# A change to a kernel

A Trainium2 kernel in raw Bass. Each change is traced through the code before it is run; then its result is given, and at the end why.

## The inputs

From the reference program:

~~~python
kernel_name = 'mk_vit_tower_postln_d4_tok_img768_r4_2fa9ba'
~~~

The reference program's inputs, by name, type and shape:

~~~text
x: float32 [64, 3, 96, 96]
L0_tok_W_proj: float32 [192, 768]
L0_tok_b_proj: float32 [192]
L0_attn_W_up: float32 [192, 576]
L0_attn_conv_w: float32 [288, 1, 4]
L0_attn_conv_b: float32 [288]
L0_attn_Wq: float32 [288, 288]
L0_attn_Wk: float32 [288, 288]
L0_attn_Wv: float32 [288, 288]
L0_attn_Wi: float32 [864, 8]
L0_attn_bi: float32 [8]
L0_attn_Wf: float32 [864, 8]
L0_attn_bf: float32 [8]
L0_attn_norm_w: float32 [288]
L0_attn_skip: float32 []
L0_attn_W_down: float32 [288, 192]
L0_ffn_w_in: float32 [1024, 192]
L0_ffn_g_in: float32 [192]
L0_ffn_w_out: float32 [192, 512]
L0_ffn_g_out: float32 [512]
L1_attn_w_qkv: float32 [576, 192]
L1_attn_b_qkv: float32 [576]
L1_attn_w_proj: float32 [192, 192]
L1_attn_b_proj: float32 [192]
L1_attn_projection: float32 [64, 16]
L1_ffn_ln1_g: float32 [192]
L1_ffn_ln1_b: float32 [192]
L1_ffn_qkv_w: float32 [192, 576]
L1_ffn_qkv_b: float32 [576]
L1_ffn_proj_w: float32 [192, 192]
L1_ffn_proj_b: float32 [192]
L1_ffn_ln2_g: float32 [192]
L1_ffn_ln2_b: float32 [192]
L1_ffn_gate_w: float32 [192, 8]
L1_ffn_w1: float32 [8, 192, 768]
L1_ffn_b1: float32 [8, 768]
L1_ffn_w2: float32 [8, 768, 192]
L1_ffn_b2: float32 [8, 192]
L2_attn_W_mem: float32 [192, 204]
L2_attn_conv_k: float32 [4, 1, 204]
L2_attn_W_q: float32 [192, 768]
L2_attn_theta_d_raw: float32 [1, 1, 12, 16, 4]
L2_attn_decay_slopes: float32 [12]
L2_attn_score_scale: float32 [12]
L2_attn_tanh_scale: float32 [12]
L2_attn_W_re: float32 [12, 16, 96]
L2_attn_W_im: float32 [12, 16, 96]
L2_attn_norm_scale: float32 [1, 1, 12, 16]
L2_attn_gate_W: float32 [192, 12]
L2_attn_gate_b: float32 [12]
L2_attn_skip_down_W: float32 [192, 48]
L2_attn_skip_up_W: float32 [48, 1152]
L2_attn_highway_scale: float32 [1, 1, 12, 1]
L2_attn_out_W: float32 [576, 192]
L2_ffn_gate_w: float32 [16, 192]
L2_ffn_shared_wg: float32 [2, 192, 768]
L2_ffn_shared_wu: float32 [2, 192, 768]
L2_ffn_shared_wd: float32 [2, 768, 192]
L2_ffn_wg: float32 [16, 192, 768]
L2_ffn_wu: float32 [16, 192, 768]
L2_ffn_wd: float32 [16, 768, 192]
L3_attn_w_in: float32 [576, 192]
L3_attn_w_out: float32 [192, 192]
L3_ffn_router_w: float32 [192, 8]
L3_ffn_wi: float32 [8, 192, 768]
L3_ffn_wo: float32 [8, 768, 192]
~~~

## The kernel

This version passes the check below. Parts that the changes do not touch are left out, as marked.

~~~python
from contextlib import ExitStack
import concourse.bass as bass
from concourse import mybir
F32 = mybir.dt.float32
BF16 = mybir.dt.bfloat16
ALU = mybir.AluOpType
ACT = mybir.ActivationFunctionType
AX = mybir.AxisListType.X
AXY = mybir.AxisListType.XY
D = 192
CH = 96
IMG = 36
T = 3 * IMG
NT = 22
G = 2
NP = NT // G
C = G * T
BIG = 1e30
LN_EPS = 1e-5
EXP_LN = "natural_log_exp_and_others"
BLOCK = 128
MAXB = 51
TOK = 64 * IMG
DEPTH = (TOK + BLOCK - 1) // BLOCK
WAY = 4
FF = 512
LAST = D + 2
# ... lines 28 to 37 left out
    def then(self, ins, sem=None):
        if sem is None:
            self.n += 1
            ins.then_inc(self.chain, 1)
            self.eng.wait_ge(self.chain, self.n)
        else:
            ins.then_inc(sem, 1)
            self.eng.wait_ge(sem, self.now)
# ... lines 46 to 49 left out
class Stage:
    def __init__(self, nc, name, cst):
        self.nc, self.name, self.ctx = nc, name, ExitStack()
        self.psum, self.bank, self.cst = cst.get("psum"), 0, cst
        self.own, self.before = [], cst.get("semaphores", [])
# ... lines 55 to 60 left out
    def sb(self, name, shape, dt=F32):
        return self.ctx.enter_context(self.nc.sbuf_tensor(f"{self.name}_{name}", shape, dt))
# ... lines 63 to 89 left out
class Ahead:
    def __init__(self, nc, A, cst, plans):
        self.nc, self.ctx, self.cst = nc, ExitStack(), cst
        self.A, self.plans = A, plans
# ... lines 94 to 104 left out
    def sb(self, name, shape, dt=F32):
        return self.ctx.enter_context(self.nc.sbuf_tensor(f"ahead_{self.key}_{name}", shape, dt))
def bcast(ap, n):
    return bass.AP(tensor=ap.tensor, offset=ap.offset, ap=[[0, n]] + list(ap.ap))
# ... lines 109 to 140 left out
    def add(self, L, y, x=None):
# ... lines 142 to 174 left out
    for L in lanes:
        L.need(*need)
        L.settle()
        ins = make(L.u)
# ... lines 179 to 189 left out
    def add(self, L, y, x=None):
# ... lines 191 to 211 left out
def stage_tok(nc, A, h, cst):
    K = 768 // 128
    with Stage(nc, "tok", cst) as S:
# ... lines 215 to 217 left out
        py = S.ps([128, 4, 512])
        s_w, s_const, s_y, s_h = S.sems("w", "const", "y", "h")
        s_x = S.sems(*(f"x{p}" for p in range(NP)))
        with nc.Block() as block:
            @block.sync
            def _(sp):
                sp.dma_start(w[:], A["tok_w"].rearrange("(k p) n -> p k n", p=128)).then_inc(s_w, 16)
                for p in range(NP):
                    sp.dma_start(x[:, p].rearrange("p k n -> p (k n)"), A["x"][p]).then_inc(s_x[p], 16)
                    if p == 0:
                        sp.dma_start(b[:], bcast(A["tok_b"], T)).then_inc(s_w, 16)
# ... lines 229 to 233 left out
            def _(pe):
                pe.wait_ge(s_w, 32)
# ... lines 236 to 246 left out
            def _(dve):
                dve.wait_ge(s_w, 32)
                for t in range(NT):
                    dve.wait_ge(s_y, t + 1)
                    dve.tensor_tensor(h[:, t, :], py[0:T, t % 4, 0:D], b[:], ALU.add).then_inc(s_h, 1)
def clear_rows(sp, cst, half):
    shelves = cst["xs"].rearrange("(a p) n -> p a n", p=BLOCK)[:, half * 8 * DEPTH:(half + 1) * 8 * DEPTH + half]
# ... lines 254 to 263 stand in the diff
    wvT = S.sb("wvT", [CH, MC, INNER])
# ... lines 265 to 284 stand in the diff
        (wvT[:], A["ml_wvT"].rearrange("(k p) n -> p k n", p=CH)),
        (wgq[:], A["ml_wgq"].rearrange("(k p) n -> p k n", p=128)),
# ... lines 287 to 299 stand in the diff
def stage_mlstm(nc, A, h, cst):
    NH, DH, INNER, MC = 8, 36, 288, 3
# ... lines 302 to 319 stand in the diff
        gf = S.sb("gf", [NH, 6, C])
        gm = S.sb("gm", [128, C])
        thr = S.sb("thr", [T, G, NH])
        dd = S.sb("dd", [T, G, 2, 4 * T])
        cc = S.sb("cc", [T, G, 2, 4 * T])
# ... lines 325 to 343 stand in the diff
        with nc.Block() as block:
            @block.sync
            def _(sp):
                S.arrived(sp, s_w)
# ... lines 348 to 350 left out
            def _(pool):
                def products(p):
                    pool.wait_ge(c_xs, MC * (p + 1))
                    pool.wait_ge(c_sz, p + 1)
                    if p:
# ... lines 356 to 362 stand in the diff
                    pool.wait_ge(g_y, p + 1)
                    pool.wait_ge(g_m, 2 * p + 2)
                    for a in range(2):
                        r = slice(64 * a, 64 * a + NH)
                        ins = pool.tensor_tensor(right[r], gm[r, :].rearrange("p (u n) -> p u n", u=G).unsqueeze(2).broadcast_to([NH, G, 4, T]),
# ... lines 368 to 376 stand in the diff
                    spread_peaks(p)
                    if p in (5, 10):
                        pool.wait_ge(g_r, p + 1)
# ... lines 380 to 382 left out
            def _(pe):
                def turn(p):
                    if p:
                        pe.wait_ge(c_v, p)
# ... lines 387 to 428 stand in the diff
                    if p:
                        pe.wait_ge(c_e, 4 * p)
                    project(p, wq, 4, p_q, True)
                def keys(p):
                    if p:
                        pe.wait_ge(c_c, 4 * p)
                    project(p, wk, 6, p_k, False)
                def thresholds(p):
                    pe.wait_ge(g_t, p + 1)
                    for u in range(G):
                        ins = pe.transpose(bank(2)[0:T, u * NH:u * NH + NH], gf[:, 5, cols(u)], ident[0:NH, 0:NH])
                    ins.then_inc(p_t, 1)
                def scores(p):
# ... lines 442 to 446 left out
                    if p + 1 < NP:
                        pe.wait_ge(c_xm, 2 * p + 4)
                        pe.wait_ge(c_z, 2 * p + 4)
# ... lines 450 to 464 left out
                def attend(p):
                    pe.wait_ge(c_v, p + 1)
                    for u in range(G):
                        for a in range(2):
# ... lines 469 to 471 left out
                            for j in range(4):
                                hd = 2 * j + a
                                ins = pe.matmul(bank(2 + u)[0:T, hd * 37:hd * 37 + 37], cc[:, u, a, j * T:j * T + T], vs[:, p % 2, u, hd, :],
                                                start=(a == 0 and j == 0), stop=True, skip_group_check=True)
                    ins.then_inc(p_o, 1)
                def turn_back(p):
# ... lines 478 to 485 stand in the diff
                    if p + 1 < NP:
# ... lines 487 to 516 stand in the diff
                up(1)
                thresholds(0)
                for p in range(NP):
                    more = p + 1 < NP
                    scores(p)
                    if more:
                        values(p + 1)
# ... lines 524 to 535 left out
                        bits.totals(pe)
                    if more:
                        thresholds(p + 1)
            @block.scalar
# ... lines 540 to 552 stand in the diff
                    if p:
                        act.wait_ge(g_y, p)
                    for m in range(MC):
                        act.wait_ge(c_conv, MC * p + m + 1)
                        act.activation(xs[:, m], xc[:, m], ACT.Silu).then_inc(c_xs, 1)
                    act.wait_ge(c_z, 2 * p + 2)
                    act.activation(sz[:], zr[:], ACT.Silu).then_inc(c_sz, 1)
# ... lines 560 to 570 left out
                def roots(p):
# ... lines 572 to 574 left out
                    act.activation(sm[:, 4], sm[:, 4], ACT.Exp, scale=-0.5).then_inc(n_root, 1)
                def gates(p):
                    act.wait_ge(g_f, p + 1)
                    act.activation(gf[:, 1], gf[:, 1], ACT.Exp, scale=-1.0).then_inc(g_e, 1)
                    act.wait_ge(g_e, p + 1)
                    act.activation(gf[:, 1], gf[:, 1], ACT.Ln, bias=1.0).then_inc(g_l, 1)
                def queries(p):
                    act.wait_ge(g_i, p + 1)
                    for i in range(2):
                        act.wait_ge(p_q, 2 * p + i + 1)
                        act.copy(qT[:, 2 * i:2 * i + 2], pair(4 + i, 2, 128)).then_inc(c_q, 1)
# ... lines 586 to 619 left out
            def _(dve):
                L, N = Chain(dve, g_line), Chain(dve, n_line)
                def conv(p):
                    if p:
                        dve.wait_ge(c_xs, MC * p)
                    by_image = lambda x, m: x[:, m].rearrange("p (g n) -> p g n", n=IMG)
                    for j in range(4):
                        for m in range(MC):
                            if j == 0:
                                dve.wait_ge(c_xm, 2 * p + 1 + m // 2)
                                ins = dve.tensor_scalar(xc[:, m], xm[:, m], cw[:, m, 3:4], cb[:, m:m + 1], ALU.mult, ALU.add)
                            else:
                                ins = dve.scalar_tensor_tensor(by_image(xc, m)[:, :, j:], by_image(xm, m)[:, :, 0:IMG - j], cw[:, m, 3 - j:4 - j],
                                                               by_image(xc, m)[:, :, j:], ALU.mult, ALU.add)
                            if j == 3:
                                ins.then_inc(c_conv, 1)
                        if j < 3:
                            Y.then(ins)
                def values(p):
                    dve.wait_ge(p_v, p + 1)
                    if p >= 2:
                        dve.wait_ge(p_o, p - 1)
# ... lines 642 to 649 stand in the diff
                    if p:
                        dve.wait_ge(g_r, p)
                    L.then(dve.scalar_tensor_tensor(gf[:, 2], gf[:, 0], 0.0, gf[:, 1], ALU.min, ALU.subtract))
                    L.then(dve.tensor_tensor_scan(gf[:, 3], first0[:], gf[:, 2], 0.0, ALU.mult, ALU.add))
                    L.then(dve.tensor_tensor(gf[:, 4], gf[:, 4], gf[:, 3], ALU.subtract))
                    dve.tensor_tensor_scan(gm[0:NH], firstneg[:], gf[:, 4], 0.0, ALU.add, ALU.max).then_inc(g_m, 1)
                    dve.tensor_copy(left[32:32 + NH], gf[:, 4])
                    dve.tensor_copy(left[96:96 + NH], gf[:, 4])
                    dve.wait_ge(g_m, 2 * p + 1)
                    dve.tensor_copy(gm[64:64 + NH], gm[0:NH]).then_inc(g_m, 1)
                    dve.scalar_tensor_tensor(gf[:, 5], gf[:, 3], -1.0, gm[0:NH], ALU.mult, ALU.subtract).then_inc(g_t, 1)
                def keys(p):
                    for i in range(2):
                        dve.wait_ge(p_k, 2 * p + i + 1)
                        dve.tensor_copy(kT[:, 2 * i:2 * i + 2], pair(6 + i, 2, 128)).then_inc(c_k, 1)
# ... lines 665 to 685 left out
                def normalise(p):
# ... lines 687 to 692 left out
                    N.then(dve.tensor_tensor(r, r, sm[:, 1], ALU.mult))
                    dve.tensor_tensor(hn[:], heads(2)[:, :, :, 0:DH], r.unsqueeze(3).broadcast_to([T, G, NH, DH]), ALU.mult).then_inc(c_hn, 1)
                def gated(p):
                    dve.wait_ge(p_hn, p + 1)
# ... lines 697 to 703 stand in the diff
                def settle(g):
                    dve.wait_ge(rest.root, g + 1)
                    for t in range(*rest.groups[g]):
                        rest.level(dve, t)
# ... lines 708 to 715 left out
                dve.wait_ge(s_w, 1)
                per = wv[:].rearrange("p k (h n) -> p (k h) n", n=DH)
                W = Chain(dve, s_mean)
                W.then(dve.tensor_reduce(wmean[:], per, AX, ALU.add))
                W.then(dve.tensor_scalar(wmean[:], wmean[:], 1.0 / DH, None, ALU.mult))
                dve.tensor_tensor(per, per, wmean[:].unsqueeze(2).broadcast_to([CH, MC * NH, DH]), ALU.subtract).then_inc(s_wv, 1)
# ... lines 722 to 734 stand in the diff
                conv(1)
                for p in range(NP):
                    more = p + 1 < NP
                    weigh(p)
                    if more:
                        values(p + 1)
# ... lines 741 to 777 left out
class BitWeights:
    SPOT = 500
    def __init__(self, S, cst):
        self.bufs, self.bank, self.K = cst["ahead"]["bf"], S.psum[:, 7, :], None
# ... lines 782 to 796 left out
    def scalar(self, act, i):
        w1, w2, rnd, wsc = self.bufs[0], self.bufs[1], self.bufs[7], self.bufs[9]
        act.wait_ge(self.scaled, 1)
        if i < 2:
            act.activation(w1[:, i], w1[:, i], ACT.Identity, bias=rnd[0:CH, 0:1], scale=wsc[0:CH, 2:3]).then_inc(self.rounded, 1)
        else:
            act.activation(w2[:], w2[:], ACT.Identity, bias=rnd[:, 0:1], scale=wsc[:, 3:4]).then_inc(self.rounded, 1)
# ... lines 804 to 828 left out
def stage_bitffn(nc, A, h, cst):
    TOP = 127.0 / 1e-5
    ident, side, half = cst["ident"], cst["side"], cst["half"]
    with Stage(nc, "bf", cst) as S:
# ... lines 833 to 841 left out
        SUM, PEAK, RSTD, RW, STEP, INV, SCALE, DEQ = range(8)
        groups = ((0, 4), (4, 10), (10, NT))
        rest = Rest(S, h, ((0, 8), (8, 18), (18, NT)))
        bank = lambda b: S.psum[:, b, :]
# ... lines 846 to 856 left out
        with nc.Block() as block:
# ... lines 858 to 974 left out
            def _(act):
# ... lines 976 to 981 left out
                def quantised(p):
                    act.wait_ge(v_qi, group_of(G * p) + 1)
                    for u in range(G):
                        t = G * p + u
                        act.activation(side[:, t, :], side[:, t, :], ACT.Identity, bias=rnd[0:T, 0:1],
                                       scale=first(SCALE, t, t + 1)).then_inc(a_xs, 1)
# ... lines 988 to 993 left out
                def gated(t):
# ... lines 995 to 999 left out
                    act.activation(sg[:, u], bank(2 * u + 1)[0:T, :], ACT.Silu, scale=first(DEQ, t, t + 1)).then_inc(a_sg, 1)
# ... lines 1001 to 1005 left out
                def requantised(t):
                    p, u = t // G, t % G
                    act.wait_ge(v_qm, p + 1)
                    act.activation(pg[:, p % 3, u], pg[:, p % 3, u], ACT.Identity, bias=rnd[0:T, 0:1],
                                   scale=second(SCALE, t, t + 1)).then_inc(a_ys, 1)
# ... lines 1011 to 1124 left out
def weights_performer(S, A):
    wqk = S.sb("wqk", [CH + 1, 2, 2 * D])
    wv = S.sb("wv", [CH + 1, 2, D])
    wo = S.sb("wo", [CH + 1, 2, D])
    proj = S.sb("proj", [CH, 128])
    bufs = (wqk, wv, wo, proj)
# ... lines 1131 to 1136 left out
    def __init__(self, S, h, groups, mv=None):
# ... lines 1138 to 1173 left out
def stage_performer(nc, A, h, cst):
    NH, DH, GR, M = 12, 16, 3, 64
    ident, same = cst["ident"], cst["same"]
    with Stage(nc, "pf", cst) as S:
        (wqk, wv, wo, proj) = cst["ahead"]["pf"]
        hT = S.sb("hT", [CH + 1, 2, 2, C])
# ... lines 1180 to 1189 left out
        bank = lambda b: S.psum[:, b, :]
# ... lines 1191 to 1194 left out
        def cols(u):
            return slice(u * T, u * T + T)
        with nc.Block() as block:
# ... lines 1198 to 1204 left out
            def _(pool):
                F = Chain(pool, s_fix)
# ... lines 1207 to 1213 left out
            def _(pe):
# ... lines 1215 to 1238 left out
                def values(p):
                    pe.wait_ge(c_q, p + 1)
                    for u in range(G):
                        for k in range(2):
                            n = CH + k
                            ins = pe.matmul(bank(BY)[0:T, u * D:u * D + D], hT[0:n, p % 2, k, cols(u)], wv[0:n, k, :],
                                            start=(k == 0), stop=(k == 1))
                    ins.then_inc(p_v, 1)
                def features(p, x, done):
                    for m in range(2):
                        for j in range(GR):
                            r = slice(32 * j, 32 * j + 32)
                            ins = pe.matmul(bank(j)[:, m * C:m * C + C], proj[r, :], x[r, m, :], start=(m == 0), stop=True,
                                            skip_group_check=True)
# ... lines 1253 to 1331 left out
            def _(act):
# ... lines 1333 to 1347 left out
                def values(p):
                    act.wait_ge(p_v, p + 1)
                    if p >= 2:
                        act.wait_ge(p_o, 2 * (p - 1))
                    for u in range(G):
                        flat = vz[:, p % 2, u].rearrange("p a b n -> p (a b n)").rearrange("p (a n) -> p a n", n=64)
                        for e in range(2):
                            src = bank(BY)[0:T, u * D:u * D + D].rearrange("p (a e n) -> p a e n", e=2, n=DH)[:, :, e, :]
                            ins = act.copy(flat[:, :, 48 * e:48 * e + DH], src)
                    ins.then_inc(c_v, 1)
# ... lines 1358 to 1446 left out
        ins = dve.bn_stats(self.st[:, t, :], self.src[:, t, :])
# ... lines 1448 to 1466 left out
def weights_attention(S, A):
    wqk = S.sb("wqk", [CH + 1, 2, 2 * D])
    wv = S.sb("wv", [CH + 1, 2, D])
# ... lines 1470 to 1473 left out
    bufs = (wqk, wv, wo, lg, lb, kmask)
# ... lines 1475 to 1479 left out
def stage_attention(nc, A, h, cst):
    NH, DH, GR = 12, 16, 3
    ident, smask, side = cst["ident"], cst["smask"], cst["side"]
    with Stage(nc, "at", cst) as S:
        (wqk, wv, wo, lg, lb, kmask) = cst["ahead"]["at"]
        r2 = S.sb("r2", [T, 3, NT])
        xn = S.sb("xn", [T, 2, G, D])
        hT = S.sb("hT", [CH + 1, 2, 2, C])
# ... lines 1488 to 1498 left out
        after = Rest(S, side, [(0, 8), (8, 16), (16, 20), (20, 22)], cst["mv"])
        bank = lambda b: S.psum[:, b, :]
# ... lines 1501 to 1504 left out
        def cols(u):
            return slice(u * T, u * T + T)
        with nc.Block() as block:
# ... lines 1508 to 1512 left out
            def _(pool):
                F = Chain(pool, s_fix)
# ... lines 1515 to 1527 left out
            def _(pe):
# ... lines 1529 to 1558 left out
                def values(p):
                    pe.wait_ge(c_q, p + 1)
                    for u in range(G):
                        for k in range(2):
                            n = CH + k
                            ins = pe.matmul(bank(BY)[0:T, u * D:u * D + D], hT[0:n, p % 2, k, cols(u)], wv[0:n, k, :],
                                            start=(k == 0), stop=(k == 1))
                    ins.then_inc(p_v, 1)
# ... lines 1567 to 1654 left out
            def _(act):
# ... lines 1656 to 1661 left out
                def queries(p):
                    act.wait_ge(p_q, p + 1)
                    act.activation(q[:, p % 2], bank(BY)[0:CH, 0:2 * C].rearrange("p (m n) -> p m n", m=2), ACT.Copy,
                                   scale=DH ** -0.5).then_inc(c_q, 1)
                def values(p):
                    act.wait_ge(p_v, p + 1)
                    for u in range(G):
                        flat = vz[:, p % 2, u].rearrange("p a b n -> p (a b n)").rearrange("p (a n) -> p a n", n=64)
                        for e in range(2):
                            src = bank(BY)[0:T, u * D:u * D + D].rearrange("p (a e n) -> p a e n", e=2, n=DH)[:, :, e, :]
                            ins = act.copy(flat[:, :, 48 * e:48 * e + DH], src)
                        ins.then_inc(c_v, 1)
# ... lines 1674 to 1778 left out
def choose(dve, chose, iota, picks, a, b, TOP, E):
    for x, y in ((a, min(b, NT - 1)), (NT - 1, b)):
        if x < y:
            rows = own(x)
# ... lines 1783 to 1789 left out
def send_rows(pool, cst, rows, TOP, tiles):
    for t in tiles:
        n = own(t)
        for c in range(TOP):
            at = bass.IndirectOffsetOnAxis(ap=cst["spots"][0:n, t, c:c + 1], axis=0)
# ... lines 1795 to 1824 left out
def make_route(kind):
# ... lines 1826 to 1829 left out
    def stage_route(nc, A, h, cst):
        ident, side, mv, gates, xT, spots, owner, place, mine = [
            cst[k] for k in "ident side mv gates xT spots owner place mine".split()]
        rows = xT[0:T].rearrange("p a n -> p (a n)")[:, 0:NT * LAST].rearrange("p (t n) -> p t n", n=LAST) if gelu else cst["hw"]
# ... lines 1834 to 1836 left out
        with Stage(nc, "rt_" + kind, cst) as S:
# ... lines 1838 to 1840 left out
            hT = S.sb("hT", [128, 2, 2, C])
# ... lines 1842 to 1846 left out
            both = S.sb("both", [T, NT, E]) if TOP == 2 else chose[:, :, 0]
# ... lines 1848 to 1864 left out
            with nc.Block() as block:
# ... lines 1866 to 1877 left out
                def _(pe):
# ... lines 1879 to 1888 left out
                    def logits(p):
# ... lines 1890 to 1894 left out
                        for u in range(G):
                            o, cols = (2 * p + u - groups[g][0]) * E, slice(u * T, (u + 1) * T)
# ... lines 1897 to 2035 left out
        self.rows = cst["ys"][first:first + self.TOP * TOK].rearrange("(c n) d -> n c d", c=self.TOP)
# ... lines 2037 to 2087 left out
DEEP = 3
# ... lines 2089 to 2097 left out
def make_blocks(kind):
# ... lines 2099 to 2110 left out
    def stage_blocks(nc, A, h, cst):
        ident, owner, place = cst["ident"], cst["owner"], cst["place"]
# ... lines 2113 to 2115 left out
        KY, KT = KEPT if last else 4, 2 * KEPT
# ... lines 2117 to 2126 left out
            to = S.sb("to", [128, KT], mybir.dt.uint32)
            at = S.sb("at", [128, 2, KT])
# ... lines 2129 to 2396 left out
                            dve.tensor_tensor(h[:, t, :], h[:, t, :], cst["side"][:, t, :], ALU.add)
# ... lines 2398 to 2401 left out
def stage_shared(nc, A, h, cst):
    HID, KC = 768, 6
    N, W = SHARED, 2 * BLOCK
    NC = TOK // W
    E, TOP, NB = 16, 2, block_count("swiglu")
    ident, xT = cst["ident"], cst["xT"]
    gates, spots, rows = cst["gates"], cst["spots"], cst["hw"]
    wg, iota, before, ones, upto, steps = [cst[k] for k in ("wgswiglu", "iota", "earlier", "ones", "upto", "steps")]
# ... lines 2410 to 2420 left out
        both = S.sb("both", [T, NT, E])
# ... lines 2422 to 2644 left out
    def then(self, ins):
        self.n += 1
        ins.then_inc(self.sem, 1)
        self.eng.wait_ge(self.sem, self.n)
def weights_spectral(S, A):
    NH, M, NM, ND = 12, 4, 204, 216
    F = D * M
# ... lines 2652 to 2654 left out
    wq = S.sb("wq", [CH, 2, F])
# ... lines 2656 to 2670 left out
    bufs = (wm, ck, wj, wq, wsd, wy, hws, wo, tri, ta, slope, dist, ssc, tsc, nsc, theta, wint, rt, ltw)
    gate = A["sp_wg"].rearrange("(k p) n -> p k n", p=CH)
# ... lines 2673 to 2682 left out
class SpectralWeights:
    STEPS = 15
    def __init__(self, S, cst):
        self.bufs, self.K = cst["ahead"]["sp"], None
# ... lines 2687 to 2695 left out
    def step(self, dve, i):
        NH, M, NM, LAT = 12, 4, 204, 48
        TH_MIN, TH_MAX = 0.001, 3.0
        (wm, ck, wj, wq, wsd, wy, hws, wo, tri, ta, slope, dist, ssc, tsc, nsc, theta, wint, rt, ltw) = self.bufs
# ... lines 2700 to 2742 left out
        elif i < self.STEPS:
            (r, g), v = ((64, 0), (0, 1))[(i - 11) // 2], (i - 11) % 2
            rows = slice(r, r + LAT)
# ... lines 2746 to 2748 left out
def stage_spectral(nc, A, h, cst):
    NH, DH, M, NM, ND = 12, 16, 4, 204, 216
    F = D * M
    HF = F // 2
    LAT = 48
    ident = cst["ident"]
    with Stage(nc, "sp", cst) as S:
        (wm, ck, wj, wq, wsd, wy, hws, wo, tri, ta, slope, dist, ssc, tsc, nsc, theta, wint, rt, ltw) = cst["ahead"]["sp"]
# ... lines 2757 to 2774 left out
        bank = lambda b: S.psum[:, b, :]
# ... lines 2776 to 2782 left out
        def cols(u):
            return slice(u * T, u * T + T)
# ... lines 2785 to 2788 left out
        with nc.Block() as block:
# ... lines 2790 to 2853 left out
            def _(pe):
# ... lines 2855 to 2917 left out
                def mixed(p, v, b0, done):
# ... lines 2919 to 2932 left out
                def values(p):
                    if p + 1 < NP:
                        pe.wait_ge(c_q, G * (p + 1) + 2)
                    mixed(p, 0, 4, p_yv)
# ... lines 2937 to 3158 left out
def stage_quantised(nc, A, h, cst):
    NH, DH, GR, HT = 12, 16, 3, NT * T
    ident, side = cst["ident"], cst["side"]
    hT = cst["xT"][0:CH]
    with Stage(nc, "qa", cst) as S:
# ... lines 3164 to 3198 left out
        bank = lambda b: S.psum[:, b, :]
# ... lines 3200 to 3207 left out
        def pair(p):
            return slice(p * C, p * C + C)
# ... lines 3210 to 3221 left out
        with nc.Block() as block:
# ... lines 3223 to 3268 left out
            def _(pe):
# ... lines 3270 to 3287 left out
                def values(p):
                    if p >= 2:
                        pe.wait_ge(c_v, p - 1)
                    for u in range(G):
                        o = p * C + u * T
                        for c in range(2):
                            ins = pe.matmul(bank(6 + p % 2)[0:T, u * D:u * D + D], hT[:, c, o:o + T], wi[:, c, 2 * D:3 * D],
                                            start=(c == 0), stop=(c == 1))
                    ins.then_inc(p_v, 1)
# ... lines 3297 to 3406 left out
            def _(act):
# ... lines 3408 to 3416 left out
                def values(p):
                    act.wait_ge(p_v, p + 1)
                    act.copy(tiles(side, p), bank(6 + p % 2)[0:T, 0:2 * D].rearrange("p (u n) -> p u n", u=G)).then_inc(c_v, 1)
                def scaled(x, i, done):
                    rows = x.shape[0]
# ... lines 3422 to 3521 left out
            def _(dve):
# ... lines 3523 to 3549 left out
                def whole(p):
# ... lines 3551 to 3554 left out
                    dve.tensor_scalar(own, q[:, :, pair(p)].rearrange("p m (a n) -> p m a n", n=IMG), ROUND, None,
                                      ALU.subtract).then_inc(c_z, 1)
                    for e in range(2):
                        dve.tensor_scalar(kz[:, p % 2, :, e, :], k[:, :, pair(p)], ROUND, kmask[:, e:e + 1], ALU.subtract,
                                          ALU.mult).then_inc(c_z, 1)
# ... lines 3560 to 3580 left out
                def rounded(p):
# ... lines 3582 to 3584 left out
                    dve.tensor_scalar(cT[:, p % 2], cf[:, :, pair(p)], ROUND, None, ALU.subtract).then_inc(c_cT, 1)
# ... lines 3586 to 3607 left out
                dve.wait_ge(s_w, 1)
# ... lines 3609 to 3634 left out
                dve.wait_ge(s_fix, 5)
# ... lines 3636 to 3672 left out
                for p in range(NP):
# ... lines 3674 to 3676 left out
                    if p:
                        dve.wait_ge(c_o, p)
                        largest(tm[:, 5, p - 1:p], cf[:, :, pair(p - 1)]).then_inc(s_tm, 1)
                dve.wait_ge(c_o, NP)
                largest(tm[:, 5, NP - 1:NP], cf[:, :, pair(NP - 1)]).then_inc(s_tm, 1)
# ... lines 3682 to 3689 left out
                for p in range(NP):
# ... lines 3691 to 3693 left out
                    largest(tm[0:CH, 6, p:p + 1], yf[:, :, pair(p)]).then_inc(s_tm, 1)
# ... lines 3695 to 3754 left out
def tower(nc, A, out, h_in=None):
    cst = {}
    with Stage(nc, "tower", cst) as S:
# ... lines 3758 to 3760 left out
        cst |= {"ident": S.sb("ident", [128, 128]), "same": S.sb("same", [T, 4, T]), "smask": S.sb("smask", [T, 4, T])}
        loaded = ["ident", "same", "smask"]
        cst["out"] = out
        cst["psum"] = S.ctx.enter_context(nc.psum_tensor("psum", [128, 8, 512], F32))
        cst["wide"] = S.sb("side", [128, NT, D])
        cst["side"] = cst["wide"][0:T]
        cst["xs"] = nc.dram_tensor("rows_in", ((16 * DEPTH + 1) * BLOCK, LAST), F32, kind="Internal").ap()
        cst["both"] = nc.dram_tensor("rows_shared", (TOK, D), F32, kind="Internal").ap()
# ... lines 3769 to 3779 left out
        s_c, s_z = S.sems("const", "zeros")
        cst["clean"], cst["zeros"] = S.sem("clean"), S.sb("zeros", [128, LAST])
# ... lines 3782 to 3788 left out
        with nc.Block() as block:
            @block.gpsimd
            def _(pool):
                pool.memset(cst["zeros"][:], 0.0).then_inc(s_z, 1)
# ... lines 3793 to 3815 left out
def layout(I):
    import numpy as np
    A = {}
# ... lines 3819 to 3824 left out
    same = n[:, None] // IMG == n[None, :] // IMG
    A["same"] = np.repeat(same[:, None, :], 4, 1)
    A["smask"] = np.repeat(np.where(same, 0.0, -BIG)[:, None, :], 4, 1)
    at = np.arange(C)
    A["first0"] = np.tile((at % IMG != 0) * 1.0, (8, 1))
    A["firstneg"] = np.tile(np.where(at % IMG == 0, -BIG, 0.0), (8, 1))
    left, right, pick = np.zeros((128, G, T)), np.zeros((128, G, 4, T)), np.zeros((128, 4, T))
    spare = list(range(8, 32)) + list(range(40, 64))
    for a in (0, 64):
        left[a:a + 8] = -1.0
        for j in range(4):
            right[a + 32 + 2 * j + a // 64, :, j] = 1.0
            pick[a + 2 * j + a // 64, j] = 1.0
        for i in range(3):
            left[a + spare[i]] = n // IMG == i
            right[a + spare[i]] = np.where(n // IMG == i, 0.0, -BIG)
        for i in range(1, IMG):
# ... lines 3842 to 3848 stand in the diff
    A["ml_wq"] = high(I["L0_attn_Wq"], 1)
    A["ml_wk"] = high(I["L0_attn_Wk"], 1)
    A["ml_wv"] = I["L0_attn_Wv"]
    A["ml_wqT"], A["ml_wkT"], A["ml_wvT"] = A["ml_wq"].T, A["ml_wk"].T, np.asarray(A["ml_wv"]).T
# ... lines 3853 to 3868 stand in the diff
    A["bf_gi"], A["bf_go"] = I["L0_ffn_g_in"], I["L0_ffn_g_out"]
    w, b = np.asarray(I["L1_attn_w_qkv"]).T, np.asarray(I["L1_attn_b_qkv"])
    A["pf_wqk"], A["pf_bqk"] = w[:, 0:384], b[None, 0:384]
    A["pf_wv"], A["pf_bv"] = w[:, 384:], b[None, 384:]
    A["pf_wo"], A["pf_bo"] = I["L1_attn_w_proj"].T, np.asarray(I["L1_attn_b_proj"])[None]
    pr = np.zeros((CH, 128), np.float32)
# ... lines 3875 to 3877 left out
    A["iota"] = np.tile(np.arange(16), (T, G, 1))
# ... lines 3879 to 3965 left out
    A = {k: nc.dram_tensor("in_" + k, v.shape, F32, kind="ExternalInput").ap() for k, v in arrays.items()}
# ... lines 3967 to 3971 left out
~~~

## The check

Each version is built for the chip and then run in the instruction-level simulator with its race detector on. The run must end, and the outputs must be finite and agree with the reference within bounds. A version can fail by a data race, a semaphore race, a deadlock, NaN or inf, wrong values, a read of memory that it has not written, or a refusal by the build. The simulator fills memory that was never written with NaN and refuses most reads of bytes that still belong to an earlier tile.

## Change 1, to the kernel above

~~~diff
--- before.py
+++ after.py
@@ -254,10 +254,10 @@
     sp.dma_start(shelves, cst["zeros"][:].unsqueeze(1).broadcast_to([128, 8 * DEPTH + half, LAST])).then_inc(cst["clean"], 16)
 def weights_mlstm(S, A):
     NH, DH, INNER, MC = 8, 36, 288, 3
-    wup = S.sb("wup", [CH, 2, 2 * INNER])
+    wup = S.sb("wup", [128, 2, 2 * MC * 128])
     wupT = S.sb("wupT", [CH, MC, D])
-    wq = S.sb("wq", [CH, MC, 512])
-    wk = S.sb("wk", [CH, MC, 512])
+    wq = S.sb("wq", [128, MC, 512])
+    wk = S.sb("wk", [128, MC, 512])
     wv = S.sb("wv", [CH, MC, INNER])
     wqT = S.sb("wqT", [128, 4, INNER])
     wkT = S.sb("wkT", [128, 4, INNER])
@@ -265,20 +265,20 @@
     wgq = S.sb("wgq", [128, 4, 128])
     wgk = S.sb("wgk", [128, 4, 128])
     wgv = S.sb("wgv", [CH, MC, 128])
-    wgx = S.sb("wgx", [CH + 1, 2, 128])
-    wd = S.sb("wd", [CH, MC, D])
-    cw = S.sb("cw", [CH, MC, 4])
-    cb = S.sb("cb", [CH, MC])
-    nw = S.sb("nw", [CH, MC])
-    skip = S.sb("skip", [CH, 1])
+    bif = S.sb("bif", [128, 1])
+    wd = S.sb("wd", [128, MC, D])
+    cw = S.sb("cw", [128, MC, 4])
+    cb = S.sb("cb", [128, MC])
+    nw = S.sb("nw", [128, MC])
+    skip = S.sb("skip", [128, 1])
     first0 = S.sb("first0", [NH, C])
     firstneg = S.sb("firstneg", [NH, C])
     left = S.sb("left", [128, C])
     right = S.sb("right", [128, G, 4, T])
     pick = S.sb("pick", [128, 4, T])
-    bufs = (wup, wupT, wq, wk, wv, wqT, wkT, wvT, wgq, wgk, wgv, wgx, wd, cw, cb, nw, skip, first0, firstneg, left, right, pick)
+    bufs = (wup, wupT, wq, wk, wv, wqT, wkT, wvT, wgq, wgk, wgv, bif, wd, cw, cb, nw, skip, first0, firstneg, left, right, pick)
     return bufs, [
-        (wup[:], A["ml_wup"].rearrange("(k p) n -> p k n", p=CH)),
+        (wup[:].rearrange("p k n -> p (k n)"), A["ml_wup"]),
         (wv[:], A["ml_wv"].rearrange("(k p) n -> p k n", p=CH)),
         (wqT[:], A["ml_wqT"].rearrange("(k p) n -> p k n", p=128)),
         (wkT[:], A["ml_wkT"].rearrange("(k p) n -> p k n", p=128)),
@@ -287,13 +287,13 @@
         (wgk[:], A["ml_wgk"].rearrange("(k p) n -> p k n", p=128)),
         (wgv[:], A["ml_wgv"].rearrange("(k p) n -> p k n", p=CH)),
         (wupT[:], A["ml_wupT"].rearrange("(k p) n -> p k n", p=CH)),
-        (wgx[CH:CH + 1, 1], A["ml_bif"]),
-        (wq[:], A["ml_wq"].rearrange("(k p) n -> p k n", p=CH)),
-        (wk[:], A["ml_wk"].rearrange("(k p) n -> p k n", p=CH)),
-        (wd[:], A["ml_wd"].rearrange("(k p) n -> p k n", p=CH)),
-        (cw[:], A["ml_cw"].rearrange("(k p) n -> p k n", p=CH)),
+        (bif[:], A["ml_bif"]),
+        (wq[:, 0:2], A["ml_wq"][0:256].rearrange("(k p) n -> p k n", p=128)), (wq[0:64, 2], A["ml_wq"][256:320]),
+        (wk[:, 0:2], A["ml_wk"][0:256].rearrange("(k p) n -> p k n", p=128)), (wk[0:64, 2], A["ml_wk"][256:320]),
+        (wd[:, 0:2], A["ml_wd"][0:256].rearrange("(k p) n -> p k n", p=128)), (wd[96:128, 2], A["ml_wd"][256:288]),
+        (cw[:], A["ml_cw"].rearrange("(k p) n -> p k n", p=128)),
         (cb[:], A["ml_cb"]), (nw[:], A["ml_nw"]),
-        (skip[:], bcast(A["ml_skip"], CH)),
+        (skip[:], bcast(A["ml_skip"], 128)),
         (first0[:], A["first0"]), (firstneg[:], A["firstneg"]),
         (left[:], A["ml_left"]), (right[:].rearrange("p u j n -> p (u j n)"), A["ml_right"]),
         (pick[:].rearrange("p j n -> p (j n)"), A["ml_pick"])]
@@ -302,18 +302,20 @@
     QS = DH ** -0.5
     ident = cst["ident"]
     with Stage(nc, "ml", cst) as S:
-        (wup, wupT, wq, wk, wv, wqT, wkT, wvT, wgq, wgk, wgv, wgx, wd, cw, cb, nw, skip, first0, firstneg,
+        (wup, wupT, wq, wk, wv, wqT, wkT, wvT, wgq, wgk, wgv, bif, wd, cw, cb, nw, skip, first0, firstneg,
          left, right, pick) = cst["ahead"]["ml"]
         wgm = S.sb("wgm", [CH, MC, 128])
         wmean = S.sb("wmean", [CH, MC * NH])
-        hT = S.sb("hT", [CH + 1, 2, 2, C])
-        xm = S.sb("xm", [CH, MC, C])
-        zr = S.sb("zr", [CH, MC, C])
-        xc = S.sb("xc", [CH, MC, C])
-        xs = S.sb("xs", [CH, MC, C])
-        sz = S.sb("sz", [CH, MC, C])
-        scale = S.sb("scale", [CH, 2, MC, C])
-        shift = S.sb("shift", [CH, 2, MC, C])
+        wgx = S.sb("wgx", [128, 2, 128])
+        wuv = S.sb("wuv", [128, 2, INNER])
+        hT = S.sb("hT", [128, 2, 2, C])
+        xm = S.sb("xm", [128, MC, C])
+        zr = S.sb("zr", [128, MC, C])
+        xc = S.sb("xc", [128, MC, C])
+        xs = S.sb("xs", [128, MC, C])
+        sz = S.sb("sz", [128, MC, C])
+        scale = S.sb("scale", [128, 2, MC, C])
+        shift = S.sb("shift", [128, 2, MC, C])
         vs = S.sb("vs", [T, 2, G, NH, DH + 1])
         qT = S.sb("qT", [128, 4, C])
         kT = S.sb("kT", [128, 4, C])
@@ -325,19 +327,19 @@
         hn = S.sb("hn", [T, G, NH, DH])
         sq = S.sb("sq", [T, G, NH, DH])
         sm = S.sb("sm", [T, 6, G, NH])
-        y = S.sb("y", [CH, MC, C])
+        y = S.sb("y", [128, MC, C])
         rest = Rest(S, h, ((0, 8), (8, 18), (18, NT)))
         bits = BitWeights(S, cst)
         bank = lambda b: S.psum[:, b, :]
-        (s_w, s_fix, s_mean, s_wv, p_wg, c_wgm, p_wgx, s_gate, p_A, c_A, p_up, c_xm, c_z, c_conv, c_xs, c_sz, g_y,
+        (s_w, s_fix, s_mean, s_wv, p_wuv, s_wuv, p_wg, c_wgm, p_wgx, s_gate, p_A, c_A, p_up, c_xm, c_z, c_conv, c_xs, c_sz, g_y,
          p_v, c_v, g_f, g_e, g_l, g_line, g_i, g_m, g_t, g_r, p_q, c_q, p_k, c_k, p_t, c_thr, p_d, c_e, p_s, c_c,
          p_o, n_sum, c_sq, n_line, n_var, n_ln, n_root, c_hn, p_hn, y_line, c_y, p_y, c_add) = S.sems(
-            *("w fix mean wv p_wg c_wgm p_wgx gate p_A c_A p_up c_xm c_z c_conv c_xs c_sz g_y "
+            *("w fix mean wv p_wuv wuv p_wg c_wgm p_wgx gate p_A c_A p_up c_xm c_z c_conv c_xs c_sz g_y "
               "p_v c_v g_f g_e g_l g_line g_i g_m g_t g_r p_q c_q p_k c_k p_t c_thr p_d c_e p_s c_c "
               "p_o n_sum c_sq n_line n_var n_ln n_root c_hn p_hn y_line c_y p_y c_add").split())
         def cols(u):
             return slice(u * T, u * T + T)
-        def pair(b, n, rows=CH):
+        def pair(b, n, rows=128):
             return bank(b)[0:rows, 0:n * C].rearrange("p (m n) -> p m n", n=C)
         def heads(b):
             return S.psum[0:T, b:b + G, 0:NH * 37].rearrange("p u (h n) -> p u h n", n=37)
@@ -356,7 +358,7 @@
                         pool.wait_ge(g_r, p)
                     if p >= 2:
                         pool.wait_ge(c_y, p - 1)
-                    pool.tensor_tensor(scale[:, p % 2], sz[:], nw[:].unsqueeze(2).broadcast_to([CH, MC, C]), ALU.mult)
+                    pool.tensor_tensor(scale[:, p % 2], sz[:], nw[:].unsqueeze(2).broadcast_to([128, MC, C]), ALU.mult)
                     F.then(pool.tensor_scalar(shift[:, p % 2], xs[:], skip[:, 0:1], None, ALU.mult))
                     pool.tensor_tensor(shift[:, p % 2], shift[:, p % 2], sz[:], ALU.mult).then_inc(g_y, 1)
                 def spread_peaks(p):
@@ -368,9 +370,7 @@
                                                  pick[r].unsqueeze(1).broadcast_to([NH, G, 4, T]), ALU.mult)
                     ins.then_inc(g_r, 1)
                 F = Chain(pool, s_fix)
-                F.then(pool.memset(hT[CH:CH + 1], 1.0))
                 F.then(pool.memset(vs[:], 1.0))
-                F.then(pool.memset(wgx[0:CH], 0.0))
                 bits.constants(pool)
                 for p in range(NP):
                     products(p)
@@ -387,42 +387,54 @@
                     for k in range(2):
                         for u in range(G):
                             o = k * C + u * T
-                            ins = pe.transpose(bank(0)[0:CH, o:o + T], h[:, 2 * p + u, k * CH:(k + 1) * CH], ident[0:T, 0:T])
+                            ins = pe.transpose(bank(0)[:, o:o + T], h[:, 2 * p + u, 64 * k:64 * k + 128], ident[0:T, 0:T])
                     ins.then_inc(p_A, 1)
                 def up(p):
                     pe.wait_ge(c_A, p + 1)
                     if p:
                         pe.wait_ge(c_v, p)
+                    def out(m):
+                        return bank((0, 1, 4)[m // 2])[:, m % 2 * C:m % 2 * C + C]
                     for m in range(2 * MC):
                         if p and m == 4:
                             pe.wait_ge(c_q, 2 * p - 1)
                             pe.wait_ge(g_i, p)
-                        o = m % 2 * C
-                        for k in range(2):
-                            ins = pe.matmul(bank((0, 1, 4)[m // 2])[0:CH, o:o + C], wup[:, k, m * CH:(m + 1) * CH], hT[0:CH, p % 2, k, :],
-                                            start=(k == 0), stop=(k == 1))
-                        if m % 2:
-                            ins.then_inc(p_up, 1)
+                        side = m in (2, 4, 5)
+                        pe.matmul(out(m), wup[:, side, m * 128:(m + 1) * 128], hT[:, p % 2, side, :],
+                                  start=(m % 2 == 0), stop=False, skip_group_check=True)
+                    for pair_of in ((0, 2), (1, 4), (3, 5)):
+                        for side, m in enumerate(pair_of):
+                            r = slice(64 - 64 * side, 128 - 64 * side)
+                            ins = pe.matmul(out(m), wup[r, 1 - side, m * 128:(m + 1) * 128], hT[r, p % 2, 1 - side, :],
+                                            start=False, stop=True, skip_group_check=True)
+                            if m in (1, 3, 5):
+                                ins.then_inc(p_up, 1)
                 def values(p):
                     pe.wait_ge(c_xm, 2 * p + 2)
                     pe.wait_ge(c_z, 2 * p + 1)
                     for u in range(G):
                         if p:
                             pe.wait_ge(c_e, 4 * (p - 1) + u + 1)
-                        for k in range(MC):
-                            ins = pe.matmul(bank(u)[0:T, 0:INNER], xm[:, k, cols(u)], wv[:, k, :], start=(k == 0), stop=(k == MC - 1))
+                        pe.matmul(bank(u)[0:T, 0:INNER], hT[:, p % 2, u, cols(u)], wuv[:, u, :], start=True, stop=False)
+                    for u in range(G):
+                        r = slice(64 - 64 * u, 128 - 64 * u)
+                        ins = pe.matmul(bank(u)[0:T, 0:INNER], hT[r, p % 2, 1 - u, cols(u)], wuv[r, 1 - u, :], start=False, stop=True)
                     ins.then_inc(p_v, 1)
                 def project(p, w, b0, done, gate):
+                    def out(m):
+                        return bank(b0 + m // 2)[:, m % 2 * C:m % 2 * C + C]
                     for m in range(4):
-                        o = m % 2 * C
-                        for k in range(MC):
+                        for k in range(2):
                             pe.wait_ge(c_xs, MC * p + k + 1)
-                            ins = pe.matmul(bank(b0 + m // 2)[:, o:o + C], w[:, k, m * 128:(m + 1) * 128], xs[:, k, :],
-                                            start=(k == 0), stop=(k == MC - 1 and not (gate and m == 0)))
+                            pe.matmul(out(m), w[:, k, m * 128:(m + 1) * 128], xs[:, k, :], start=(m % 2 == 0 and k == 0), stop=False,
+                                      skip_group_check=True)
                         if gate and m == 0:
-                            for k in range(2):
-                                n = CH + k
-                                ins = pe.matmul(bank(b0)[:, 0:C], wgx[0:n, k, :], hT[0:n, p % 2, k, :], start=False, stop=(k == 1))
+                            pe.matmul(out(0), wgx[:, 0, :], hT[:, p % 2, 0, :], start=False, stop=False, skip_group_check=True)
+                            pe.matmul(out(0), wgx[64:128, 1, :], hT[64:128, p % 2, 1, :], start=False, stop=False, skip_group_check=True)
+                    pe.wait_ge(c_xs, MC * (p + 1))
+                    for m in (0, 2, 1, 3):
+                        r = slice(32 * (m // 2), 32 * (m // 2) + 32)
+                        ins = pe.matmul(out(m), w[r, 2, m * 128:(m + 1) * 128], xs[r, 2, :], start=False, stop=True, skip_group_check=True)
                         if m % 2:
                             ins.then_inc(done, 1)
                 def queries(p):
@@ -478,8 +490,9 @@
                     pe.wait_ge(c_hn, p + 1)
                     for u in range(G):
                         for m in range(MC):
-                            ins = pe.transpose(bank(2 + u)[0:CH, m * T:m * T + T],
-                                               hn[:, u].rearrange("p h n -> p (h n)")[:, m * CH:(m + 1) * CH], ident[0:T, 0:T])
+                            at = (0, 128, INNER - 128)[m]
+                            ins = pe.transpose(bank(2 + u)[:, m * T:m * T + T],
+                                               hn[:, u].rearrange("p h n -> p (h n)")[:, at:at + 128], ident[0:T, 0:T])
                     ins.then_inc(p_hn, 1)
                 def output(p):
                     pe.wait_ge(c_y, p + 1)
@@ -487,30 +500,36 @@
                         pe.wait_ge(c_q, 2 * p + 4)
                     for u in range(G):
                         for k in range(MC):
-                            ins = pe.matmul(bank(5)[0:T, u * D:u * D + D], y[:, k, cols(u)], wd[:, k, :], start=(k == 0), stop=(k == MC - 1))
+                            r = slice(96 if k == MC - 1 else 0, 128)
+                            ins = pe.matmul(bank(5)[0:T, u * D:u * D + D], y[r, k, cols(u)], wd[r, k, :], start=(k == 0), stop=(k == MC - 1))
                     ins.then_inc(p_y, 1)
                 turn(0)
                 pe.wait_ge(s_w, 1)
                 up(0)
                 for m in range(MC):
+                    to = min((m + 1) * 128, INNER)
                     for k in range(8):
                         wT, w = (wqT, wgq) if k < 4 else (wkT, wgk)
-                        pe.matmul(bank(2)[0:CH, m * 128:m * 128 + 128], wT[:, k % 4, m * CH:(m + 1) * CH], w[:, k % 4, :],
+                        pe.matmul(bank(2)[0:to - m * 128, m * 128:m * 128 + 128], wT[:, k % 4, m * 128:to], w[:, k % 4, :],
                                   start=(k == 0), stop=(k == 7))
                     for k in range(MC):
                         ins = pe.matmul(bank(3)[0:CH, m * 128:m * 128 + 128], wvT[:, k, m * CH:(m + 1) * CH], wgv[:, k, :],
                                         start=(k == 0), stop=(k == MC - 1))
                 ins.then_inc(p_wg, 1)
                 pe.wait_ge(s_wv, 1)
-                values(0)
+                for c in range(2):
+                    for m in range(MC):
+                        ins = pe.matmul(bank(6 + c)[:, 0:INNER], wupT[:, m, 64 * c:64 * c + 128], wv[:, m, :], start=(m == 0), stop=(m == MC - 1))
+                ins.then_inc(p_wuv, 1)
                 pe.wait_ge(c_wgm, 1)
                 for c in range(2):
                     for m in range(MC):
-                        ins = pe.matmul(bank(5)[0:CH, c * 128:c * 128 + 128], wupT[:, m, c * CH:(c + 1) * CH], wgm[:, m, :],
+                        ins = pe.matmul(bank(5)[:, c * 128:c * 128 + 128], wupT[:, m, 64 * c:64 * c + 128], wgm[:, m, :],
                                         start=(m == 0), stop=(m == MC - 1))
                 ins.then_inc(p_wgx, 1)
+                pe.wait_ge(s_wuv, 1)
+                values(0)
                 turn(1)
-                pe.wait_ge(s_fix, 3)
                 pe.wait_ge(s_gate, 1)
                 queries(0)
                 keys(0)
@@ -540,13 +559,13 @@
             def _(act):
                 def turned(p):
                     act.wait_ge(p_A, p + 1)
-                    act.copy(hT[0:CH, p % 2], pair(0, 2)).then_inc(c_A, 1)
+                    act.copy(hT[:, p % 2], pair(0, 2)).then_inc(c_A, 1)
                 def raised(p):
                     act.wait_ge(p_up, 3 * p + 1)
                     act.copy(xm[:, 0:2], pair(0, 2)).then_inc(c_xm, 1)
                     act.wait_ge(p_up, 3 * p + 2)
-                    act.copy(xm[:, 2], bank(1)[0:CH, 0:C]).then_inc(c_xm, 1)
-                    act.copy(zr[:, 0], bank(1)[0:CH, C:2 * C]).then_inc(c_z, 1)
+                    act.copy(xm[:, 2], bank(1)[:, 0:C]).then_inc(c_xm, 1)
+                    act.copy(zr[:, 0], bank(1)[:, C:2 * C]).then_inc(c_z, 1)
                     act.wait_ge(p_up, 3 * p + 3)
                     act.copy(zr[:, 1:3], pair(4, 2)).then_inc(c_z, 1)
                 def silu(p):
@@ -642,8 +661,8 @@
                     dve.tensor_copy(vs[:, p % 2, :, :, 0:DH], S.psum[0:T, 0:G, 0:INNER].rearrange("p u (h n) -> p u h n", n=DH)).then_inc(c_v, 1)
                 def forget(p):
                     dve.wait_ge(p_q, 2 * p + 1)
-                    L.then(dve.tensor_copy(gf[:, 0], bank(4)[64:64 + NH, 0:C]))
-                    dve.tensor_copy(gf[:, 4], bank(4)[0:NH, 0:C]).then_inc(g_i, 1)
+                    L.then(dve.tensor_scalar(gf[:, 0], bank(4)[64:64 + NH, 0:C], bif[64:64 + NH, 0:1], None, ALU.add))
+                    dve.tensor_scalar(gf[:, 4], bank(4)[0:NH, 0:C], bif[0:NH, 0:1], None, ALU.add).then_inc(g_i, 1)
                     dve.scalar_tensor_tensor(gf[:, 1], gf[:, 0], -1.0, gf[:, 0], ALU.mult, ALU.max).then_inc(g_f, 1)
                 def decay(p):
                     dve.wait_ge(g_l, p + 1)
@@ -697,7 +716,7 @@
                     dve.wait_ge(g_y, p + 1)
                     by_tile = lambda x: x.rearrange("p m (u n) -> p u m n", u=G)
                     for u in range(G):
-                        ins = dve.tensor_tensor(by_tile(y[:])[:, u], bank(2 + u)[0:CH, 0:MC * T].rearrange("p (m n) -> p m n", n=T),
+                        ins = dve.tensor_tensor(by_tile(y[:])[:, u], bank(2 + u)[:, 0:MC * T].rearrange("p (m n) -> p m n", n=T),
                                                 by_tile(scale[:, p % 2])[:, u], ALU.mult)
                     Y.then(ins)
                     dve.tensor_tensor(y[:], y[:], shift[:, p % 2], ALU.add).then_inc(c_y, 1)
@@ -722,13 +741,16 @@
                 conv(0)
                 dve.wait_ge(p_wg, 1)
                 dve.tensor_copy(wgm[:].rearrange("p m n -> p (m n)"), bank(3)[0:CH, 0:MC * 128]).then_inc(c_wgm, 1)
-                mixed = bank(2)[0:CH, 0:MC * 128].rearrange("p (m n) -> p m n", n=128)
+                mixed = bank(2)[:, 0:MC * 128].rearrange("p (m n) -> p m n", n=128)
+                dve.wait_ge(p_wuv, 1)
+                dve.tensor_copy(wuv[:], S.psum[:, 6:8, 0:INNER]).then_inc(s_wuv, 1)
                 for e in range(2):
-                    dve.tensor_copy(wq[:, :, 64 * e:64 * e + NH], mixed[:, :, 64 * e:64 * e + NH])
-                dve.wait_ge(s_fix, 3)
+                    dve.tensor_copy(wq[:, 0:2, 64 * e:64 * e + NH], mixed[:, 0:2, 64 * e:64 * e + NH])
+                    dve.tensor_copy(wq[0:32, 2, 64 * e:64 * e + NH], mixed[0:32, 2, 64 * e:64 * e + NH])
+                dve.wait_ge(p_wgx, 1)
+                dve.tensor_copy(wgx[:].rearrange("p k n -> p (k n)"), bank(5)[:, 0:2 * 128]).then_inc(s_gate, 1)
+                dve.wait_ge(s_fix, 1)
                 values(0)
-                dve.wait_ge(p_wgx, 1)
-                dve.tensor_copy(wgx[0:CH].rearrange("p k n -> p (k n)"), bank(5)[0:CH, 0:2 * 128]).then_inc(s_gate, 1)
                 forget(0)
                 decay(0)
                 keys(0)
@@ -3842,7 +3864,10 @@
             left[a + spare[i + 2]] = n % IMG == i
             right[a + spare[i + 2]] = np.where(n % IMG < i, -BIG, 0.0)
     A["ml_left"], A["ml_right"], A["ml_pick"] = left.reshape(128, C), right.reshape(128, -1), pick.reshape(128, -1)
-    A["ml_wup"] = I["L0_attn_W_up"]
+    ch = np.concatenate([np.arange(256), np.tile(np.arange(256, 288), 4)])
+    w = np.asarray(I["L0_attn_W_up"])
+    w = np.concatenate([w[:, ch], w[:, 288 + ch]], 1)
+    A["ml_wup"] = np.stack([w[0:128], w[64:192]], 1).reshape(128, -1)
     A["ml_wupT"] = np.asarray(I["L0_attn_W_up"])[:, 0:288].T
     def high(w, axis):
         return np.roll(spread(w, axis, 36, 64), 28, axis)
@@ -3853,16 +3878,17 @@
     g = np.zeros((864, 128), np.float32)
     g[:, 0:8] = I["L0_attn_Wi"]
     g[:, 64:72] = I["L0_attn_Wf"]
+    A["ml_wq"], A["ml_wk"] = [np.concatenate([w, w[256:288]]) for w in (A["ml_wq"], A["ml_wk"])]
     A["ml_wgq"] = high(g[0:288], 0)
     A["ml_wgk"] = high(g[288:576], 0)
     A["ml_wgv"] = g[576:]
     A["ml_wd"] = I["L0_attn_W_down"]
-    A["ml_cw"] = np.asarray(I["L0_attn_conv_w"]).reshape(288, 4)
-    A["ml_cb"] = np.asarray(I["L0_attn_conv_b"]).reshape(3, CH).T
-    A["ml_nw"] = np.asarray(I["L0_attn_norm_w"]).reshape(3, CH).T
+    A["ml_cw"] = np.asarray(I["L0_attn_conv_w"]).reshape(288, 4)[ch]
+    A["ml_cb"] = np.asarray(I["L0_attn_conv_b"]).reshape(288)[ch].reshape(3, 128).T
+    A["ml_nw"] = np.asarray(I["L0_attn_norm_w"]).reshape(288)[ch].reshape(3, 128).T
     A["ml_skip"] = np.asarray(I["L0_attn_skip"]).reshape(1)
-    A["ml_bif"] = np.zeros((1, 128), np.float32)
-    A["ml_bif"][0, 0:8], A["ml_bif"][0, 64:72] = I["L0_attn_bi"], I["L0_attn_bf"]
+    A["ml_bif"] = np.zeros((128, 1), np.float32)
+    A["ml_bif"][0:8, 0], A["ml_bif"][64:72, 0] = I["L0_attn_bi"], I["L0_attn_bf"]
     A["ones"] = np.ones((128, 128))
     A["bf_w1"] = I["L0_ffn_w_in"].T
     A["bf_w2"] = I["L0_ffn_w_out"].T
~~~

### Trace

1. Diff, in order.
- Weights: `wup` becomes [128,2,768], `wq`/`wk`/`wd` and the channel buffers take 128 partitions, `bif` [128,1] replaces `wgx` in the prefetch list; the loads change to match.
- Stage: new `wgx` [128,2,128] and `wuv` [128,2,288]; new semaphores `p_wuv`, `s_wuv`; `pair` defaults to 128 rows.
- Pool: the memsets of `hT` and `wgx` go, leaving `vs` as the first `F.then`.
- PE: `turn`, `up`, `values`, `project`, `turn_back`, `output` and the prologue are rewritten, on banks 0-7.
- ACT copies 128 rows. DVE adds the bias in `forget`, copies `wuv` and `wgx`, and reorders the prologue.
- Layout: `ch` tiles channels 256-287 four times; arrays change to match.

2. Semaphore names. The tuple has `s_wv, p_wuv, s_wuv, p_wg`; the string has `wv p_wuv wuv p_wg`. The positions agree.

3. Is `wup` indexed correctly? `np.stack([w[0:128], w[64:192]], 1)` gives slot 0 = rows 0-127 and slot 1 = rows 64-191. The first pass of `up` takes slot 1 for m=2,4,5 and slot 0 for m=0,1,3. In `pair_of` (0,2), m=0 gets `r`=64:128 of slot 1, which is rows 128-191; m=2 gets 0:64 of slot 0, rows 0-63. (1,4) and (3,5) repeat this. Each m sums all 192 rows once. `hT` has the same two windows from `64 * k:64 * k + 128`, ending at column 192. `side` is a Python bool, which is an integer 0 or 1 as an index.

4. Accumulation bits in `up`: m=0 starts bank 0 and clears its bits; m=1 writes columns 216:432 without start, so it overwrites; the second pass adds. Bank 1 (m=2,3) and bank 4 (m=4,5) do likewise. No other start falls on those banks between the passes.

5. Can two row tiles write one bank together? The second pass runs m=0 (rows 64:128, bank 0), 2 (0:64, bank 1), 1 (64:128, bank 0), 4 (0:64, bank 4), 3 (64:128, bank 1), 5 (0:64, bank 4). Neighbours on different row tiles use different banks. Bank 1 is met by m=2 and by m=3, but m=1 and m=4 lie between, each on its own row tile, and the Trainium skill says matmuls start and complete in program order. m=3 follows m=1 on its tile, and m=2 is ahead of both m=1 and m=4.

6. `p_up` rises after m=1, 3, 5. At 3p+1 bank 0 is complete, at 3p+2 bank 1, at 3p+3 bank 4. ACT reads bank 0 while PE goes on in banks 4 and 1, then bank 1 while PE is in bank 4: no shared bank. The matmul into bank 4 for p≥1 still follows `c_q` 2p-1 and `g_i` p.

7. `values`: u=0 takes `hT` slot 0 and `wuv` slot 0, then rows 64:128 of slot 1 into bank 0; u=1 takes slot 1, then rows 0:64 of slot 0 into bank 1. Both sums are full. `wuv` = W_up(x part, 64c..64c+127) times the centred `wv`, from K=96 over three chunks; it is issued after `s_wv`. That equals `xm @ wv`. Does `turned(p+2)` overwrite `hT` under it? `turn(p+2)` waits `c_v` ≥ p+2, which follows `values(p+1)`, so this closes. `xm` now has only conv as reader; `silu(p)` waits `c_conv` on ACT. The printed definitions leave the ACT loop order out, yet no wait here was taken from it.

8. `project`: chunks 0 and 1 are K=128. Chunk 2 uses rows 0:32 for m=0,1 and 32:64 for m=2,3. `wq[0:64,2]` is loaded from rows 256:320, which are rows 256:288 twice. `xs[0:64,2]` holds the tiled channels, since m=2 of `up` writes all 128 rows. Rows 64:128 of `wq[:,2]` are never written and never read. Row tile 0 writes only bank b0 and row tile 1 only b0+1. m=0's start comes before m=1, and m=2's before m=3. `done` rises on m=1 and m=3, after all four regions' partners: m=0 before m=1, m=2 before m=3.

9. The early matmuls now wait only for `c_xs` 3p+1 and 3p+2. Was the third count guarding a bank? All three `c_conv` increments lie in the j=3 pass of one `conv`, after every earlier DVE function, and ACT's xs activations follow its earlier copies. Bank 4's zr copy for p=0 is earlier on the ACT queue. No guard is lost on the printed lines. On PE `xs` is last read by m=3, which carries the final `p_q`/`p_k`.

10. Gate term: `wgx[:,0]` by `hT` slot 0 plus `wgx[64:128,1]` covers 192 rows. `wgx` is written on all 128 rows and 256 columns by the bank 5 copy, so the removed memset is not missed. `mixed[0:32,2]` matches the M=32 matmul (`to`=288), and blocks 0,1 have 128 rows. `wqT` is formed on the printed layout line before the concatenation, so it stays 288 wide. The bias leaves the matmul and enters through `bif[0:8]` and `bif[64:72]`, matching the new `ml_bif`. Each scalar starts at the same partition as its PSUM input; there is one tensor input, so the two-quadrant hang does not apply.

11. Prologue by hand. PE: `p_wg`, waits `s_wv`, banks 6 and 7, `p_wuv`, waits `c_wgm`, bank 5, `p_wgx`, waits `s_wuv`, `values(0)`, `turn(1)` waits `c_v` 1. DVE: `c_wgm`, waits `p_wuv`, `s_wuv`, waits `p_wgx`, `s_gate`, waits `s_fix` 1, `values(0)`. Every wait but that on `s_fix` is met by an earlier instruction of the other; no cycle. `keys(0)` writes banks 6 and 7 after `s_gate`, which follows the `wuv` copy on DVE. The `wq` patches also precede `s_gate` on that FIFO queue. `s_fix` 1 is now the memset of `vs`, so the ones column is there first, and `F` stays a serial chain.

12. Output side. Transposes at 0, 128, 160 put channels 256-287 on partitions 96:128 of block 2; `scale` and `shift` hold these channels there through the tiling. `wd[96:128,2]` gets rows 256:288, and `output` uses `slice(96, 128)` for k=2. The skill allows row tiles at 96. The unused y rows are finite, as bank 2+u is written on 128 rows. It follows full-array matmuls that share its rows.

13. Space: `wup` +1536, `bif` 4, `wuv` 2304 bytes, about 3.8 KiB; `wgx` only moves. The total cannot be formed from the printed lines. The prefetch list grows by three DMAs; how they are counted is left out. Bank 7 column 500 of `BitWeights` lies outside columns 0:432, and the old code also started groups in that bank.

14. Weighing: no fault was found. The riskiest new access is the half-height accumulation across row tiles in `up`, closed by the `pair_of` order with different banks. Remaining risks are space, unseen prefetch counting and a builder rule on row tiles. The forecast is a pass.

Verdict before the run: it passes the check (chance of passing: 80 in 100).

### Result

The version failed with a data race.

~~~text
PsumBankConflict: PSUM bank conflict (core 0): PE WRITE(psum) and the earlier PE WRITE(psum) both use PSUM bank 1, partitions 0-31, and nothing orders them: the earlier instruction is PE instruction #144 and engine PE is only synchronized with PE instructions through #136. PSUM collision: two Tensor Engine matmuls from different row tiles (stationary operands at SBUF partitions 0 and 64, tiling mode 64x128) write the same PSUM bank quadrant (partitions 0-127 and 0-127) without ordering. The PE array runs different row tiles of one tiling mode concurrently; on trn2 this is NRT error 1004 (PSUM_COLLISION) at 4 or more fp32 columns per matmul and silently wrong sums at 1-2 columns.
Prior Instruction I-524 :  PE Matmult out=[dt.float32@psum_set+512:[[4096, 128], [1, 216]]] in=[dt.float32@ml_hT_set:[[864, 64], [1, 216]], dt.float32@ahead_ml_wup_set+256:[[1536, 64], [1, 128]]] start_tensor_calc=False stop_tensor_calc=True tile_size=(64, 128) tile_position=(0, 0) 
Current Instruction I-527 :  PE Matmult out=[dt.float32@psum_set+728:[[4096, 128], [1, 216]]] in=[dt.float32@ml_hT_set+55512:[[864, 64], [1, 216]], dt.float32@ahead_ml_wup_set+99456:[[1536, 64], [1, 128]]] start_tensor_calc=False stop_tensor_calc=True tile_size=(64, 128) tile_position=(64, 0)  update:S[ml_p_up]++1
~~~

## Trying a fix

The earlier write, PE #144 (I-524), is m=2 of the second pass of `up(0)`: offset 512 is bank 1, column 0, with operands at partition 0. The current one, I-527, is m=3: 728 = 512 + 216, with `wup` at 99456 = 64 * 1536 + 768 + 384, partition 64. `pair_of` (0, 2) gives m=2 the lower half and (3, 5) gives m=3 the upper, in one 64x128 mode. The m=1 and m=4 matmuls between them are not synchronization; PE is synchronized only through #136. The fault comes from `side = m in (2, 4, 5)`, with those pairs. Step 5 relied on program order, which does not separate row tiles. A repair needs one half per bank, or a wait or an explicit drain. One half needs no wait. In the printed `values` and `project`, simultaneous tiles use different banks.

~~~diff
--- before.py
+++ after.py
@@ -400,14 +400,14 @@
                             pe.wait_ge(c_q, 2 * p - 1)
                             pe.wait_ge(g_i, p)
-                        side = m in (2, 4, 5)
+                        side = m in (2, 3)
                         pe.matmul(out(m), wup[:, side, m * 128:(m + 1) * 128], hT[:, p % 2, side, :],
                                   start=(m % 2 == 0), stop=False, skip_group_check=True)
-                    for pair_of in ((0, 2), (1, 4), (3, 5)):
-                        for side, m in enumerate(pair_of):
-                            r = slice(64 - 64 * side, 128 - 64 * side)
-                            ins = pe.matmul(out(m), wup[r, 1 - side, m * 128:(m + 1) * 128], hT[r, p % 2, 1 - side, :],
-                                            start=False, stop=True, skip_group_check=True)
-                            if m in (1, 3, 5):
-                                ins.then_inc(p_up, 1)
+                    for m in (0, 2, 1, 3, 4, 5):
+                        side = m in (2, 3)
+                        r = slice(64 - 64 * side, 128 - 64 * side)
+                        ins = pe.matmul(out(m), wup[r, 1 - side, m * 128:(m + 1) * 128], hT[r, p % 2, 1 - side, :],
+                                        start=False, stop=True, skip_group_check=True)
+                        if m % 2:
+                            ins.then_inc(p_up, 1)
                 def values(p):
                     pe.wait_ge(c_xm, 2 * p + 2)
~~~

Banks 0 and 4 now take only the half at partition 64, bank 1 only the half at 0. Each m still sums 192 rows, and `p_up` still rises for banks 0, 1 and 4 in that order. No space or semaphore is added. The main risk is a second fault behind this one: the gate term at partition 64 and the later 32-row chunk share bank 4, in different tiling modes, and left-out lines may hide another conflict. Chance of passing: 79 in 100.

The patched version passed the check.

The run confirms that the patched order passes the race detector and the value check; the patched version was not run on a chip. The patch cures the fault without a wait, since each bank now meets one half-height row tile. It gives up the even three-and-three split: the tile at partition 64 now takes four of the six matmuls and the tile at 0 takes two, and m=4 and m=5 follow each other on the same tile. The run names no other place to mend.

## Why change 1 failed

The deciding rule stands in the message and in the Trainium skill (PSUM page): different row tiles may not access one bank at the same time, and software must synchronise them. Disjoint columns do not help. Before the change each matmul of `up` took `hT[0:CH, p % 2, k, :]`, 96 rows from partition 0, so `up` had no second row tile.

On a chip, real overlap would give error 1004 at 216 columns. Whether m=1, which also precedes m=3 on tile 64, always delays m=3 long enough is not settled. Not run.

The trace in hindsight. Step 5 went wrong. It listed tiles and banks correctly and named the pair m=2 and m=3, then closed it with "the Trainium skill says matmuls start and complete in program order" and "m=1 and m=4 lie between". Order of starts and order of completions do not put m=2's completion before m=3's start. The skill's tensor engine page shows tiles of different row groups starting about 4 ns apart and running together. Two intervening matmuls are not a wait, and the second pass in the printed `up` has no `wait_ge`, which showed the gap before the run.

Step 14 repeated the error by calling the access closed through "different banks", although bank 1 was shared. A table by bank instead of by neighbour would have shown it, and the patched version passes that table. Step 8's similar question does hold: rows 0:32 write only bank `b0` and rows 32:64 only `b0 + 1`. The `values` pairs use banks 0 and 1 separately. The byte counts in step 13 are right: 1536+4+2304=3844.

To carry over. When a change splits a contraction into matmuls at different SBUF start partitions, list row tile, PSUM bank and output partitions for every one; any 32-partition quadrant of a bank written from two row tiles of one tiling mode needs a semaphore wait that covers the earlier matmul's completion, or an explicit drain, or a new assignment that gives that bank quadrant one row tile, whatever the issue order, the columns or the row-tile matmuls between them.
